# Retimed side work and routing plan in the layer-0 attention loop

A Trainium2 kernel in Tile, reviewed for correctness before it was run.

## The reference

~~~python
import numpy as np
import jax
import jax.numpy as jnp
def _softmax(x, axis=-1):
    return jax.nn.softmax(x, axis=axis)
def _gelu(x):
    return jax.nn.gelu(x, approximate=True)
def _silu(x):
    return jax.nn.silu(x)
def _sigmoid(x):
    return jax.nn.sigmoid(x)
def _layernorm(x, axis=-1, eps=1e-05):
    m = jnp.mean(x, axis=axis, keepdims=True)
    v = jnp.var(x, axis=axis, keepdims=True)
    return (x - m) / jnp.sqrt(v + eps)
def _scatter_add(tgt, idx, src, axis=0):
    return tgt.at[idx].add(src)
def _segment_sum(src, seg, n):
    return jax.ops.segment_sum(src, seg, n)
kernel_name = 'mk_xattn_ffn_d2_seqx_r4_7c2863'
def setup_inputs(seed: int=0):
    np.random.seed(seed)
    _w = jnp.asarray
    def _rec_inputs():
        import jax
        import jax.numpy as jnp
        _rk = jax.random.key(seed)
        x = -0.0003929 + 0.9999 * jax.random.normal(jax.random.fold_in(_rk, 1), (8, 256, 256), jnp.float32)
        _lenS = 256 - jax.random.randint(jax.random.fold_in(_rk, 7), (8,), 0, max(1, 256 // 4) + 1, jnp.int32)
        _lenS2 = 256 - jax.random.randint(jax.random.fold_in(_rk, 8), (8,), 0, max(1, 256 // 4) + 1, jnp.int32)
        _ctx_768P = jax.random.normal(jax.random.fold_in(_rk, 11), (8, 16, 192), jnp.float32)
        _ctx_768c = jax.random.dirichlet(jax.random.fold_in(_rk, 511), 0.3 * jnp.ones((16,), jnp.float32), (8, 256))
        _ctx_768t = jnp.einsum('bsk,bkd->bsd', _ctx_768c, _ctx_768P)
        _ctx_768t = _ctx_768t * jax.lax.rsqrt(jnp.mean(jnp.square(_ctx_768t)) + 1e-12) * 0.953939
        ctx_768 = 0.00095986 + 0.999812 * (_ctx_768t + 0.3 * jax.random.normal(jax.random.fold_in(_rk, 611), (8, 256, 192), jnp.float32))
        _validS = jnp.arange(256)[None, :] < _lenS[:, None]
        _validS2 = jnp.arange(256)[None, :] < _lenS2[:, None]
        _causal = jnp.tril(jnp.ones((256, 256), dtype=bool))
        mask_BxS2_bf1 = jnp.ones((8, 256), dtype=bool)
        return (x, ctx_768, mask_BxS2_bf1)
    x, ctx_768, mask_BxS2_bf1 = _rec_inputs()
    def _L0_xattn_setup():
        import jax, jax.numpy as jnp
        import numpy as np
        DIM = 256
        CTX_DIM = 192
        HEADS = 16
        key = jax.random.key(seed)
        ks = jax.random.split(key, 7)
        B, N, M = (4, 1024, 64)
        x = jax.random.normal(ks[0], (B, N, DIM), dtype=jnp.float32)
        context = jax.random.normal(ks[1], (B, M, CTX_DIM), dtype=jnp.float32)
        context_mask = jnp.ones((B, M), dtype=bool)
        s_d = 1.0 / np.sqrt(DIM)
        s_c = 1.0 / np.sqrt(CTX_DIM)
        Wq = jax.random.normal(ks[2], (DIM, DIM), dtype=jnp.float32) * s_d
        Wk = jax.random.normal(ks[3], (CTX_DIM, DIM), dtype=jnp.float32) * s_c
        Wv = jax.random.normal(ks[4], (CTX_DIM, DIM), dtype=jnp.float32) * s_c
        Wo = jax.random.normal(ks[5], (DIM, DIM), dtype=jnp.float32) * s_d
        return {'x': x, 'context': context, 'context_mask': context_mask, 'Wq': Wq, 'Wk': Wk, 'Wv': Wv, 'Wo': Wo}
    _L0_xattn_all = _L0_xattn_setup()
    _L0_xattn_in = {k: v for k, v in _L0_xattn_all.items() if k in ('Wq', 'Wk', 'Wv', 'Wo')}
    del _L0_xattn_all
    def _L0_ffn_setup():
        import jax, jax.numpy as jnp
        import numpy as np
        B, SEQ, DIM = (2, 1024, 256)
        E, S = (8, 128)
        HID = 4 * DIM
        SCALE = DIM ** 0.5
        def rmsnorm(x, gamma):
            n = jnp.linalg.norm(x, axis=-1, keepdims=True)
            return x / jnp.maximum(n, 1e-12) * SCALE * gamma
        key = jax.random.key(seed)
        ks = jax.random.split(key, 4)
        w_init = lambda k, shape: jax.random.normal(k, shape, dtype=jnp.float32) * 0.02
        return {'x': jax.random.normal(ks[0], (B, SEQ, DIM), dtype=jnp.float32), 'norm_gamma': jnp.ones((DIM,), jnp.float32), 'slot_norm_gamma': jnp.ones((DIM,), jnp.float32), 'slot_embeds': jax.random.normal(ks[1], (E, S, DIM), dtype=jnp.float32), 'w1': w_init(ks[2], (E, DIM, HID)), 'b1': jnp.zeros((E, HID), jnp.float32), 'w2': w_init(ks[3], (E, HID, DIM)), 'b2': jnp.zeros((E, DIM), jnp.float32)}
    _L0_ffn_all = _L0_ffn_setup()
    _L0_ffn_in = {k: v for k, v in _L0_ffn_all.items() if k in ('norm_gamma', 'slot_norm_gamma', 'slot_embeds', 'w1', 'b1', 'w2', 'b2')}
    del _L0_ffn_all
    def _L1_xattn_setup():
        import jax, jax.numpy as jnp
        import numpy as np
        N_HEADS = 16
        D_HEAD = 64
        key = jax.random.key(seed)
        ks = jax.random.split(key, 7)
        B, SQ, SKV = (2, 512, 512)
        D_MODEL, D_COND, D_ATTN = (256, 192, N_HEADS * D_HEAD)
        return {'x': jax.random.normal(ks[0], (B, SQ, D_MODEL), jnp.float32), 'cond': jax.random.normal(ks[1], (B, SKV, D_COND), jnp.float32), 'w_q': jax.random.normal(ks[2], (D_MODEL, D_ATTN), jnp.float32) * D_MODEL ** (-0.5), 'w_k': jax.random.normal(ks[3], (D_COND, D_ATTN), jnp.float32) * D_COND ** (-0.5), 'w_v': jax.random.normal(ks[4], (D_COND, D_ATTN), jnp.float32) * D_COND ** (-0.5), 'w_out': jax.random.normal(ks[5], (D_ATTN, D_MODEL), jnp.float32) * D_ATTN ** (-0.5), 'b_out': jnp.zeros((D_MODEL,), jnp.float32)}
    _L1_xattn_all = _L1_xattn_setup()
    _L1_xattn_in = {k: v for k, v in _L1_xattn_all.items() if k in ('w_q', 'w_k', 'w_v', 'w_out', 'b_out')}
    del _L1_xattn_all
    def _L1_ffn_setup():
        import jax, jax.numpy as jnp
        import numpy as np
        DIM = 256
        def _reference_tuple_inner(x, W_r, W_k, W_v, mu_r, mu_k):
            B, T, C = x.shape
            x_prev = jnp.concatenate([jnp.zeros((B, 1, C), x.dtype), x[:, :-1, :]], axis=1)
            xr = mu_r * x + (1.0 - mu_r) * x_prev
            xk = mu_k * x + (1.0 - mu_k) * x_prev
            r = jax.nn.sigmoid(jnp.einsum('btc,dc->btd', xr, W_r))
            k = jnp.einsum('btc,dc->btd', xk, W_k)
            k_act = jnp.square(jax.nn.relu(k))
            out = r * jnp.einsum('btc,dc->btd', k_act, W_v)
            new_state = x[:, -1, :]
            return (out, new_state)
        key = jax.random.key(seed)
        ks = jax.random.split(key, 6)
        B, T, C = (8, 512, DIM)
        x = jax.random.normal(ks[0], (B, T, C), dtype=jnp.float32)
        s = 1.0 / np.sqrt(C)
        W_r = jax.random.uniform(ks[1], (C, C), jnp.float32, -s, s)
        W_k = jax.random.uniform(ks[2], (C, C), jnp.float32, -s, s)
        W_v = jax.random.uniform(ks[3], (C, C), jnp.float32, -s, s)
        mu_r = jax.random.uniform(ks[4], (C,), jnp.float32)
        mu_k = jax.random.uniform(ks[5], (C,), jnp.float32)
        return {'x': x, 'W_r': W_r, 'W_k': W_k, 'W_v': W_v, 'mu_r': mu_r, 'mu_k': mu_k}
    _L1_ffn_all = _L1_ffn_setup()
    _L1_ffn_in = {k: v for k, v in _L1_ffn_all.items() if k in ('W_r', 'W_k', 'W_v', 'mu_r', 'mu_k')}
    del _L1_ffn_all
    return {'x': x, 'ctx_768': ctx_768, 'mask_BxS2_bf1': mask_BxS2_bf1, 'L0_xattn_Wq': _L0_xattn_in['Wq'], 'L0_xattn_Wk': _L0_xattn_in['Wk'], 'L0_xattn_Wv': _L0_xattn_in['Wv'], 'L0_xattn_Wo': _L0_xattn_in['Wo'], 'L0_ffn_norm_gamma': _L0_ffn_in['norm_gamma'], 'L0_ffn_slot_norm_gamma': _L0_ffn_in['slot_norm_gamma'], 'L0_ffn_slot_embeds': _L0_ffn_in['slot_embeds'], 'L0_ffn_w1': _L0_ffn_in['w1'], 'L0_ffn_b1': _L0_ffn_in['b1'], 'L0_ffn_w2': _L0_ffn_in['w2'], 'L0_ffn_b2': _L0_ffn_in['b2'], 'L1_xattn_w_q': _L1_xattn_in['w_q'], 'L1_xattn_w_k': _L1_xattn_in['w_k'], 'L1_xattn_w_v': _L1_xattn_in['w_v'], 'L1_xattn_w_out': _L1_xattn_in['w_out'], 'L1_xattn_b_out': _L1_xattn_in['b_out'], 'L1_ffn_W_r': _L1_ffn_in['W_r'], 'L1_ffn_W_k': _L1_ffn_in['W_k'], 'L1_ffn_W_v': _L1_ffn_in['W_v'], 'L1_ffn_mu_r': _L1_ffn_in['mu_r'], 'L1_ffn_mu_k': _L1_ffn_in['mu_k']}
def reference(x, ctx_768, mask_BxS2_bf1, L0_xattn_Wq, L0_xattn_Wk, L0_xattn_Wv, L0_xattn_Wo, L0_ffn_norm_gamma, L0_ffn_slot_norm_gamma, L0_ffn_slot_embeds, L0_ffn_w1, L0_ffn_b1, L0_ffn_w2, L0_ffn_b2, L1_xattn_w_q, L1_xattn_w_k, L1_xattn_w_v, L1_xattn_w_out, L1_xattn_b_out, L1_ffn_W_r, L1_ffn_W_k, L1_ffn_W_v, L1_ffn_mu_r, L1_ffn_mu_k):
    import jax
    import jax.numpy as jnp
    def _L0_xattn_ref(x, context, context_mask, Wq, Wk, Wv, Wo):
        import jax, jax.numpy as jnp
        import numpy as np
        DIM = 256
        CTX_DIM = 192
        HEADS = 16
        B, N, _ = x.shape
        M = context.shape[1]
        hd = DIM // HEADS
        scale = hd ** (-0.5)
        q = (x @ Wq).reshape(B, N, HEADS, hd).transpose(0, 2, 1, 3)
        k = (context @ Wk).reshape(B, M, HEADS, hd).transpose(0, 2, 1, 3)
        v = (context @ Wv).reshape(B, M, HEADS, hd).transpose(0, 2, 1, 3)
        scores = jnp.einsum('bhid,bhjd->bhij', q, k) * scale
        max_neg = -jnp.finfo(scores.dtype).max
        scores = jnp.where(context_mask[:, None, None, :], scores, max_neg)
        attn = jax.nn.softmax(scores, axis=-1)
        out = jnp.einsum('bhij,bhjd->bhid', attn, v)
        out = out.transpose(0, 2, 1, 3).reshape(B, N, DIM)
        return out @ Wo
    def _L0_ffn_ref(x, norm_gamma, slot_norm_gamma, slot_embeds, w1, b1, w2, b2):
        import jax, jax.numpy as jnp
        import numpy as np
        B, SEQ, DIM = (2, 1024, 256)
        E, S = (8, 128)
        HID = 4 * DIM
        SCALE = DIM ** 0.5
        def rmsnorm(x, gamma):
            n = jnp.linalg.norm(x, axis=-1, keepdims=True)
            return x / jnp.maximum(n, 1e-12) * SCALE * gamma
        xn = rmsnorm(x, norm_gamma)
        sn = rmsnorm(slot_embeds, slot_norm_gamma)
        logits = jnp.einsum('bnd,esd->bnes', xn, sn)
        dispatch = jax.nn.softmax(logits, axis=1)
        b, n, e, s = logits.shape
        combine = jax.nn.softmax(logits.reshape(b, n, e * s), axis=-1)
        slots = jnp.einsum('bnd,bnes->besd', xn, dispatch)
        h = jnp.einsum('besd,edh->besh', slots, w1) + b1[None, :, None, :]
        h = jax.nn.gelu(h, approximate=False)
        eo = jnp.einsum('besh,ehd->besd', h, w2) + b2[None, :, None, :]
        eo = eo.reshape(b, e * s, DIM)
        out = jnp.einsum('bmd,bnm->bnd', eo, combine)
        return out
    def _L1_xattn_ref(x, cond, w_q, w_k, w_v, w_out, b_out):
        import jax, jax.numpy as jnp
        import numpy as np
        N_HEADS = 16
        D_HEAD = 64
        B, SQ, _ = x.shape
        SKV = cond.shape[1]
        scale = D_HEAD ** (-0.5)
        q = (x @ w_q).reshape(B, SQ, N_HEADS, D_HEAD)
        k = (cond @ w_k).reshape(B, SKV, N_HEADS, D_HEAD)
        v = (cond @ w_v).reshape(B, SKV, N_HEADS, D_HEAD)
        attn = jnp.einsum('bqhd,bkhd->bhqk', q, k) * scale
        attn = jax.nn.softmax(attn, axis=-1)
        out = jnp.einsum('bhqk,bkhd->bqhd', attn, v).reshape(B, SQ, N_HEADS * D_HEAD)
        return out @ w_out + b_out
    def _L1_ffn_ref(x, W_r, W_k, W_v, mu_r, mu_k):
        import jax, jax.numpy as jnp
        import numpy as np
        DIM = 256
        def _reference_tuple_inner(x, W_r, W_k, W_v, mu_r, mu_k):
            B, T, C = x.shape
            x_prev = jnp.concatenate([jnp.zeros((B, 1, C), x.dtype), x[:, :-1, :]], axis=1)
            xr = mu_r * x + (1.0 - mu_r) * x_prev
            xk = mu_k * x + (1.0 - mu_k) * x_prev
            r = jax.nn.sigmoid(jnp.einsum('btc,dc->btd', xr, W_r))
            k = jnp.einsum('btc,dc->btd', xk, W_k)
            k_act = jnp.square(jax.nn.relu(k))
            out = r * jnp.einsum('btc,dc->btd', k_act, W_v)
            new_state = x[:, -1, :]
            return (out, new_state)
        return _reference_tuple_inner(x, W_r, W_k, W_v, mu_r, mu_k)[0]
    x = x + _L0_xattn_ref(_layernorm(x, axis=-1), ctx_768, mask_BxS2_bf1, L0_xattn_Wq, L0_xattn_Wk, L0_xattn_Wv, L0_xattn_Wo)
    x = x + _L0_ffn_ref(_layernorm(x, axis=-1), L0_ffn_norm_gamma, L0_ffn_slot_norm_gamma, L0_ffn_slot_embeds, L0_ffn_w1, L0_ffn_b1, L0_ffn_w2, L0_ffn_b2)
    x = x + _L1_xattn_ref(_layernorm(x, axis=-1), ctx_768, L1_xattn_w_q, L1_xattn_w_k, L1_xattn_w_v, L1_xattn_w_out, L1_xattn_b_out)
    x = x + _L1_ffn_ref(_layernorm(x, axis=-1), L1_ffn_W_r, L1_ffn_W_k, L1_ffn_W_v, L1_ffn_mu_r, L1_ffn_mu_k)
    return x
_drawn_inputs = setup_inputs
def setup_inputs(seed=0):
    import zlib
    import numpy as np
    out = dict(_drawn_inputs(seed))
    spreads = {'L0_ffn_norm_gamma': (1.0, 0.2),
     'L0_ffn_slot_norm_gamma': (1.0, 0.2),
     'L0_ffn_b1': (0.0, 0.277),
     'L0_ffn_b2': (0.0, 0.1),
     'L1_xattn_b_out': (0.0, 0.1)}
    factors = {'L1_ffn_W_r': 3.291, 'L1_ffn_mu_r': 8.0}
    for name, (base, spread) in spreads.items():
        noise = np.random.default_rng([zlib.crc32(name.encode()), seed]).standard_normal(out[name].shape)
        drawn = base * np.exp(spread * noise) if base else spread * noise
        out[name] = jnp.asarray(drawn.astype(out[name].dtype))
    for name, factor in factors.items():
        out[name] = (out[name] * factor).astype(out[name].dtype)
    return out
~~~

## The kernel before

This version deadlocked:

~~~text
DeadlockException: Deadlock detected!
Tile sn_2_1227 (needed by I-1228, InstTensorScalarPtr from kernel.py::246) is waiting for a slot of tag 'xh' of pool 'work' (bufs=3); all of that tag's slots are held by sn_1_968, xh_l0_5_944, xh_l0_6_1203.
Tile QT0_4_802 (needed by I-808, InstActivation from kernel.py::333) is waiting for a slot of tag 'QT' of pool 'p0' (bufs=3); all of that tag's slots are held by QT0_1_342, QT0_2_427, QT0_3_608.
Tile k0_2_0_1_832 (needed by I-834, InstMatmult from kernel.py::58) is waiting for a slot of tag 'mm' of pool 'ps' (bufs=3); all of that tag's slots are held by k0_2_0_0_831, nm_2_0_824, q0_4_0_803.
If the tiles on a line above must be live at the same time, raise bufs= for their tag or give some of them another tag.
  line 1232, in kernel: with _tile.TileContext(nc) as tc:
~~~

Parts that the change does not touch are left out, as marked.

~~~python
from contextlib import ExitStack
import concourse.bass as bass
import concourse.tile as tile
from concourse import mybir
from concourse.masks import make_identity
from concourse._compat import with_exitstack
F32 = mybir.dt.float32
U8 = mybir.dt.uint8
AF = mybir.ActivationFunctionType
ALU = mybir.AluOpType
AX = mybir.AxisListType
P = 128
B, S, D, C = 8, 256, 256, 192
NT = B * S // P
H = 16
HD0, HD1 = 16, 64
DA = H * HD1
E, SL, HID = 8, 128, 1024
BIG = float(2.0**100)
EPS = 1e-5
def run_grouped(steps, background, pieces, order, size=2):
    background = list(background)
# ... lines 23 to 50 left out
def kernel_body(ctx: ExitStack, tc: tile.TileContext, a: dict, out: bass.AP):
    nc = tc.nc
    const = ctx.enter_context(tc.tile_pool(name="const", bufs=1))
    stat = ctx.enter_context(tc.tile_pool(name="stat", bufs=2))
    work = ctx.enter_context(tc.tile_pool(name="work", bufs=2))
    ps = ctx.enter_context(tc.tile_pool(name="ps", bufs=1, space=bass.MemoryType.PSUM))
# ... lines 57 to 62 left out
    def ps_big(name):
        return ps.tile([P, 1024], F32, tag="big", bufs=2, name=name)
    def ps_mm(name):
        return ps.tile([P, 512], F32, tag="mm", bufs=3, name=name)
    def ps_o(name):
        return ps.tile([P, 512], F32, tag="o", bufs=1, name=name)
    moe_stats = {}
    x_sb = const.tile([P, NT, D], F32, name="x_sb")
    ctx0T = const.tile([P, B * S], F32, name="ctx0T")
    ctx1T = const.tile([P, B * S], F32, name="ctx1T")
    ident = const.tile([P, P], F32, name="ident")
    gam = const.tile([P, 2], F32, name="gam")
    sgam = const.tile([P, 2], F32, name="sgam")
    b1 = const.tile([P, E, HID // P], F32, name="b1")
    anyk = const.tile([P, B], F32, name="anyk")
    epsb = const.tile([P, 1], F32, name="epsb")
# ... lines 79 to 85 left out
    def ln_half(half, name):
        mv = stat.tile([P, 8, 2], F32, tag="mv", name=f"mv_{name}")
        for i in range(8):
            st = stat.tile([P, 6], F32, tag="bst", bufs=4, name=f"bst_{name}_{i}")
            nc.vector.bn_stats(st, x_sb[:, half * 8 + i, :])
            nc.vector.bn_aggr(mv[:, i, :], st)
        rstd = stat.tile([P, 8], F32, tag="rstd", name=f"rstd_{name}")
# ... lines 93 to 95 left out
    def ln_pair(p, name):
        mv = stat.tile([P, 4, 2], F32, tag="mvp", bufs=4, name=f"mvp_{name}")
        for i in range(4):
            st = stat.tile([P, 6], F32, tag="bst", bufs=4, name=f"bst_{name}_{i}")
            nc.vector.bn_stats(st, x_sb[:, 4 * p + i, :])
            nc.vector.bn_aggr(mv[:, i, :], st)
        rstd = stat.tile([P, 4], F32, tag="rstdp", bufs=4, name=f"rstdp_{name}")
# ... lines 103 to 105 left out
    def moe_scales(groups):
        got = []
        for g in groups:
            mv = stat.tile([P, 4, 2], F32, tag="mvp", bufs=4, name=f"mvp_moe_{g}")
            for i in range(4):
                st = stat.tile([P, 6], F32, tag="bst", bufs=4, name=f"bst_moe_{g}_{i}")
                nc.vector.bn_stats(st, x_sb[:, 4 * g + i, :])
                nc.vector.bn_aggr(mv[:, i, :], st)
            roots = stat.tile([P, 2, 4], F32, tag="roots", bufs=3, name=f"roots_{g}")
# ... lines 115 to 120 left out
        for g, (mv, roots) in zip(groups, got):
            scl = stat.tile([P, 4], F32, tag="scl", bufs=3, name=f"scl_{g}")
            rstd = stat.tile([P, 4], F32, tag="rstdm", bufs=3, name=f"rstdm_{g}")
# ... lines 124 to 129 left out
    def normed(b, mv, scl, name, of=8):
        xh = work.tile([P, 2, D], F32, tag="xh", bufs=3, name=f"xh_{name}_{b}")
# ... lines 132 to 151 left out
    snT = moe_pool.enter_context(tc.tile_pool(name="snp", bufs=1)).tile(
        [P, 2, E * SL], F32, name="snT"
    )
    pr = moe_pool.enter_context(tc.tile_pool(name="pr", bufs=1, side="right"))
    def moe_tiles(pool, i):
        return dict(
            CT=pool.tile([P, 2, E, S], F32, name=f"CT_{i}"),
            slots=[pool.tile([P, 512], F32, name=f"slots_{i}_{e}") for e in range(E)],
            w1=pool.tile([P, 2, HID], F32, name=f"w1_{i}"),
            w2=pool.tile([P, HID // P, D], F32, name=f"w2_{i}"),
            b2=pool.tile([P, D], F32, name=f"b2_{i}"),
# ... lines 163 to 168 left out
    with ExitStack() as l0:
        w0 = l0.enter_context(tc.tile_pool(name="w0", bufs=1))
        p0 = l0.enter_context(tc.tile_pool(name="p0", bufs=2))
# ... lines 172 to 176 left out
        wk = w0.tile([P, 2, 512], F32, name="wk")
# ... lines 178 to 182 left out
        maskb = w0.tile([P, B * S], U8, name="maskb")
        nc.scalar.dma_start(maskb, a["mask"].partition_broadcast(P))
        cq = w0.tile([P, 1], F32, name="cq")
        nc.scalar.dma_start(cq, a["cq"])
        wq = w0.tile([P, 2, 512], F32, name="wq")
        nc.scalar.dma_start(wq, a["wq0"].rearrange("(c p) f -> p c f", p=P))
        wv = w0.tile([P, 2, D], F32, name="wv")
# ... lines 190 to 196 left out
        wo = w0.tile([P, 2, D], F32, name="wo")
# ... lines 198 to 203 left out
        se = w0.tile([P, E, D], F32, name="se")
# ... lines 205 to 211 left out
        krows = w0.tile([P, B * S], F32, name="krows")
        kscale = stat.tile([P, B], F32, tag="kscale", bufs=1, name="kscale")
        kshift = stat.tile([P, B], F32, tag="kshift", bufs=1, name="kshift")
        ones = stat.tile([P, 1], F32, tag="kones", bufs=1, name="kones")
# ... lines 216 to 229 left out
        qscale = stat.tile([P, B], F32, tag="qscale", bufs=1, name="qscale")
        nc.vector.tensor_scalar(qscale, anyk, HD0**-0.5, None, ALU.mult)
        ssq = stat.tile([P, E], F32, tag="ssq", bufs=1, name="ssq")
        def slot_sum(e):
            sq = work.tile([P, 2, D], F32, tag="xh", bufs=3, name=f"sq_{e}")
# ... lines 235 to 241 left out
        def slot_piece(e2):
            sn = work.tile([P, 2, D], F32, tag="xh", bufs=3, name=f"sn_{e2}")
# ... lines 244 to 257 left out
        Vs = [w0.tile([P, 2, H, 32], F32, name=f"V0_{i}") for i in range(2)]
# ... lines 259 to 261 left out
        NMs = [w0.tile([P, 2, 4, P], F32, name=f"NM0_{i}") for i in range(2)]
        for m in NMs:
            nc.gpsimd.memset(m, 0.0)
        tos = []
        def keys0(p, t2):
            if t2 == 0:
                KT = p0.tile([P, 4, 512], F32, tag="KT", bufs=2, name=f"KT0_{p}")
                tos[2 * p]["KT"] = tos[2 * p + 1]["KT"] = KT
            KT = tos[2 * p]["KT"]
            tok = slice(512 * p, 512 * (p + 1))
# ... lines 272 to 290 left out
        def values0(b):
            V = tos[b]["V"] = Vs[b % 2]
# ... lines 293 to 313 left out
        def tokens0(b):
            xT = tos[b]["xT"] = p0.tile([P, 2, S], F32, tag="xT", bufs=2, name=f"xT0_{b}")
# ... lines 316 to 318 left out
        def queries0(b, t2):
            if t2 == 0:
                tos[b]["QT"] = p0.tile([P, 4, S], F32, tag="QT", bufs=3, name=f"QT0_{b}")
            pq = ps_mm(f"q0_{b}_{t2}").rearrange("p (t n) -> p t n", t=2)
            for i in range(2):
                t = 2 * t2 + i
                for c in range(2):
                    matmul(
                        pq[:, i, :],
                        lhsT=wq[:, c, t * P : (t + 1) * P],
                        rhs=tos[b]["xT"][:, c, :],
                        start=(c == 0),
                        stop=(c == 1),
                    )
            nc.scalar.activation(
                tos[b]["QT"][:, 2 * t2 : 2 * t2 + 2, :],
                pq,
                AF.Identity,
# ... lines 337 to 339 left out
        def scores(q, k):
# ... lines 341 to 345 left out
            if k:
                b, t, kc = k
                for j in range(4):
                    r = slice(32 * j, 32 * j + HD0 + 2)
                    matmul(
                        sc[j // 2][:, j % 2, 1, :],
                        lhsT=tos[b]["KT"][r, t, b % 2 * S + kc * P : b % 2 * S + (kc + 1) * P],
                        rhs=tos[b]["QT"][r, t, :],
                        start=True,
                        stop=True,
                    )
            if q:
                b, t, qb = q
                for j in range(4):
                    r = slice(32 * j, 32 * j + HD0 + 1)
                    matmul(
                        sc[j // 2][:, j % 2, 0, :],
                        lhsT=tos[b]["QT"][r, t, qb * P : (qb + 1) * P],
                        rhs=tos[b]["KT"][r, t, b % 2 * S : (b % 2 + 1) * S],
                        start=True,
                        stop=True,
                    )
            if k:
                ex = p0.tile([P, 4, S], F32, tag="ex", bufs=6, name="ex_" + "_".join(map(str, k)))
                tos[k[0]][f"ex{k[1]}{k[2]}"] = ex
            for i in range(2):
                if q:
                    nc.vector.tensor_reduce(
                        NMs[(2 * b + t // 2) % 2][
                            :, qb, t, HD0 + 1 + 64 * i : 64 * i + 64 : 32
                        ],
                        sc[i][:, :, 0, :],
                        AX.X,
                        ALU.max,
                        negate=True,
                    )
                if k:
                    tc.keep_in_program_order(
                        nc.scalar.activation(
                            ex[:, 2 - 2 * i : 4 - 2 * i, :], sc[1 - i][:, :, 1, :], AF.Exp
                        )
                    )
        def pair_maxima(b, t2, to):
            pt = ps_mm(f"nm_{b}_{t2}").rearrange("p (t q) -> p t q", t=2)
            nm = NMs[(2 * b + t2) % 2]
            for i in range(2):
                for qb in range(2):
                    transpose(pt[:, i, qb * P : (qb + 1) * P], nm[:, qb, 2 * t2 + i, :])
            qt = to["QT"][:, 2 * t2 : 2 * t2 + 2, :]
            tc.keep_in_program_order(nc.vector.tensor_tensor(qt, pt, qt, ALU.add))
        def values(b, t2, to):
            po = ps_o(f"o_{b}_{t2}").rearrange("p (t q) -> p t q", t=2)
            for i in range(2):
                t = 2 * t2 + i
                for kc in range(2):
                    for j in range(4):
                        matmul(
                            po[32 * j : 32 * j + 32, i, :],
                            lhsT=to["V"][:, kc, 4 * t + j, :],
                            rhs=to[f"ex{t}{kc}"][:, j, :],
                            start=(kc == 0),
                            stop=(kc == 1),
                        )
            if t2 == 0:
                to["ot"] = p0.tile([P, 2, S], F32, tag="ot", bufs=2, name=f"ot_{b}")
            zt = p0.tile([P, 2, 8, 32], F32, tag="zt", bufs=1, name=f"zt_{b}_{t2}")
            zs = p0.tile([P, 8, 2, HD0], F32, tag="zs", bufs=2, name=f"zs_{b}_{t2}")
            rz = stat.tile([P, 2, 8], F32, tag="rz0", bufs=2, name=f"rz_{b}_{t2}")
            nc.vector.transpose(
                zt.rearrange("p i s c -> p (i s c)"), po.rearrange("p t q -> p (t q)")
            )
            nc.vector.reciprocal(rz, zt[:, :, :, HD0])
            nc.gpsimd.tensor_tensor(
                zs,
                zt[:, :, :, 0:HD0].rearrange("p i s d -> p s i d"),
                rz.rearrange("p i s -> p s i").unsqueeze(3).to_broadcast([P, 8, 2, HD0]),
                ALU.mult,
            )
            def turn_back():
                tc.keep_in_program_order(
                    nc.vector.transpose(to["ot"][:, t2, :], zs.rearrange("p s i d -> p (s i d)"))
                )
            return turn_back
        def project(b, qb, to):
            if qb == 0:
                to["po"] = ps_mm(f"po_{b}").rearrange("p (q d) -> p q d", q=2)
            for t in range(2):
                matmul(
                    to["po"][:, qb, :],
                    lhsT=to["ot"][:, t, qb * P : (qb + 1) * P],
                    rhs=wo[:, t, :],
                    start=(t == 0),
                    stop=(t == 1),
                )
            if qb == 1:
                nc.vector.tensor_tensor(
                    x_sb[:, 2 * b : 2 * b + 2, :],
                    to["po"],
                    x_sb[:, 2 * b : 2 * b + 2, :],
                    ALU.add,
                )
        whole = {}
        def at(h, f):
            whole.setdefault(h, []).append(f)
        stats0 = [ln_pair(0, "l0_0")]
        tos += [{} for b in range(B)]
        keys0(0, 0)()
        tokens0(0)
        queries0(0, 0)
        at(0, lambda: keys0(0, 1))
        at(1, lambda: queries0(0, 1))
        at(1, lambda: tokens0(1))
        at(2, lambda: values0(0))
        at(3, lambda: queries0(1, 0))
        at(5, lambda: queries0(1, 1))
        at(9, lambda: values0(1))
        for p in range(1, 4):
            h, b = 16 * (p - 1), 2 * p
            for f, k in zip(
                (lambda b=b: tokens0(b), lambda b=b: queries0(b, 0), lambda b=b: queries0(b, 1)),
                (0, 3, 5) if h else (5, 6, 7),
            ):
                at(h + k, f)
            at(h + 2, lambda p=p: key_rows(p))
            at(h + 4, lambda p=p: keys0(p, 0))
            at(h + 15, lambda b=b: values0(b))
            at(h + 23, lambda b=b: values0(b + 1))
            at(h + 8, lambda b=b: tokens0(b + 1))
            at(h + 13, lambda b=b: queries0(b + 1, 0))
            at(h + 12, lambda p=p: keys0(p, 1))
            at(h + 15, lambda b=b: queries0(b + 1, 1))
        stats0 += [ln_pair(p, f"l0_{p}") for p in range(1, 4)]
        for e in range(E):
            at(1 + e // 2, lambda e=e: slot_sum(e))
        at(5, slot_scale)
        at(26, lambda: moe_scales([0]))
        at(60, lambda: moe_scales([1, 2]))
        for e2 in range(4):
            at(17 + 8 * e2, lambda e2=e2: slot_piece(e2))
        for b in range(B):
            for qb in range(2):
                at(8 * b + 17, lambda b=b, qb=qb: project(b, qb, tos[b]))
        lgs = [[se[:, 4 * t + 2 * m : 4 * t + 2 * m + 2, :] for m in range(2)] for t in range(2)]
        lgs = [[v.rearrange("p e d -> p (e d)") for v in u] for u in lgs]
        ems = [krows[:, 0:1024], krows[:, 1024:2048], wk.rearrange("p c f -> p (c f)")]
        dt = wq
        set0 = moe_sets[0]
        rzn0 = stat.tile([P, 4], F32, tag="rzn", bufs=2, name="rzn_0")
        turn_of_em = [0]
        def next_em():
            turn_of_em[0] += 1
            return ems[turn_of_em[0] % 3]
        def routing0(b):
            st = {}
            def prepare():
                mv, scl = moe_stats[0]
                st["xh"] = normed(b, mv, scl, "moe", of=4)
                pt = transposed(st["xh"], f"xm_{b}", transpose)
                st["xnT"] = p0.tile([P, 2, S], F32, tag="xT", bufs=2, name=f"xnT_{b}")
                for c in range(2):
                    nc.vector.tensor_scalar(
                        st["xnT"][:, c, :], pt[:, c, :], gam[:, c : c + 1], None, ALU.mult
                    )
            def by_token(t, m):
                if m == 0:
                    st["nm"] = stat.tile([P, 4], F32, tag="nm", bufs=4, name=f"nmn_{b}_{t}")
                nm = st["nm"]
                pl = ps_mm(f"ln_{b}_{t}_{m}")
                for c in range(2):
                    matmul(
                        pl,
                        lhsT=st["xnT"][:, c, t * P : (t + 1) * P],
                        rhs=snT[:, c, m * 512 : (m + 1) * 512],
                        start=(c == 0),
                        stop=(c == 1),
                    )
                nc.vector.tensor_reduce(nm[:, m : m + 1], pl, AX.X, ALU.max, negate=True)
                nc.scalar.copy(lgs[t][m], pl)
                if m == 1:
                    nc.vector.tensor_tensor(nm[:, 2:3], nm[:, 0:1], nm[:, 1:2], ALU.min)
                    en = st[f"en{t}"] = next_em()
                    z = stat.tile([P, 4], F32, tag="zm", bufs=4, name=f"zn_{b}_{t}")
                    for i in range(2):
                        nc.scalar.activation(
                            en[:, i * 512 : (i + 1) * 512],
                            lgs[t][i],
                            AF.Exp,
                            bias=nm[:, 2:3],
                            accum_out=z[:, i : i + 1],
                        )
                    nc.vector.tensor_tensor(z[:, 2:3], z[:, 0:1], z[:, 1:2], ALU.add)
                    nc.vector.reciprocal(rzn0[:, 2 * b + t : 2 * b + t + 1], z[:, 2:3])
            def turn_token(t):
                for m in range(2):
                    pt = ps_mm(f"ptn_{b}_{t}_{m}")
                    for i in range(4):
                        e = 4 * m + i
                        transpose(
                            pt[:, i * P : (i + 1) * P], st[f"en{t}"][:, e * P : (e + 1) * P]
                        )
                    nc.vector.tensor_copy(
                        set0["CT"][:, b, 4 * m : 4 * m + 4, t * P : (t + 1) * P],
                        pt.rearrange("p (e n) -> p e n", e=4),
                    )
            def by_slot(q):
                es = st[f"es{q}"] = next_em().rearrange("p (i n) -> p i n", i=4)
                nm = stat.tile([P, 4], F32, tag="nm", bufs=4, name=f"nms_{b}_{q}")
                z = stat.tile([P, 4], F32, tag="zm", bufs=4, name=f"zs_{b}_{q}")
                for h in range(2):
                    pl = ps_mm(f"ls_{b}_{q}_{h}").rearrange("p (i n) -> p i n", i=2)
                    for i in range(2):
                        k = 2 * h + i
                        for t in range(2):
                            transpose(
                                pl[:, i, t * P : (t + 1) * P],
                                lgs[t][q][:, k * P : (k + 1) * P],
                            )
                    ks = slice(2 * h, 2 * h + 2)
                    nc.vector.tensor_reduce(nm[:, ks], pl, AX.X, ALU.max, negate=True)
                    for i in range(2):
                        k = 2 * h + i
                        nc.scalar.activation(
                            es[:, k, :],
                            pl[:, i, :],
                            AF.Exp,
                            bias=nm[:, k : k + 1],
                            accum_out=z[:, k : k + 1],
                        )
                nc.vector.reciprocal(z, z)
                nc.gpsimd.tensor_tensor(
                    es, es, z.unsqueeze(2).to_broadcast([P, 4, S]), ALU.mult
                )
            def turn_slot(q):
                for t in range(2):
                    pt = ps_mm(f"pts_{b}_{q}_{t}")
                    for i in range(4):
                        transpose(
                            pt[:, i * P : (i + 1) * P],
                            st[f"es{q}"][:, i, t * P : (t + 1) * P],
                        )
                    nc.scalar.copy(dt[:, t, :], pt)
            def fill(q, c):
                pf = ps_mm(f"pf_{b}_{q}_{c}")
                for t in range(2):
                    matmul(
                        pf,
                        lhsT=st["xh"][:, t, c * P : (c + 1) * P],
                        rhs=dt[:, t, :],
                        start=(t == 0),
                        stop=(t == 1),
                    )
                for i in range(4):
                    nc.vector.tensor_scalar(
                        set0["slots"][4 * q + i][:, (2 * c + b) * SL : (2 * c + b + 1) * SL],
                        pf[:, i * P : (i + 1) * P],
                        gam[:, c : c + 1],
                        None,
                        ALU.mult,
                    )
            return prepare, by_token, turn_token, by_slot, turn_slot, fill
        for b, plan in enumerate(
            (
                "P47 T48.00 T51.01 T52.10 T53.11 U54.0 U55.1 S55.0 S56.1 D57.0 F59.00 F60.01 "
                "D62.1 F64.10 F66.11",
                "P58 T61.00 T63.01 T65.10 T67.11 U67.0 S68.0 U69.1 S69.1 D70.0 F71.00 F72.01 "
                "D73.1 F74.10 F74.11",
            )
        ):
            does = dict(zip("PTUSDF", routing0(b)))
            for step in plan.split():
                when, _, args = step[1:].partition(".")
                at(int(when), lambda f=does[step[0]], args=args: f(*map(int, args)))
        at(50, lambda: load_expert(set0, 0))
        turn_back, halves = None, []
        for h in range(8 * B + 11):
            q, k = [
                (i // 8, i % 8 // 2, i % 2) if 0 <= i < 8 * B else None for i in (h, h - 6)
            ]
            if q or k:
                scores(q, k)
            if turn_back:
                turn_back()
                turn_back = None
            for f in halves:
                f()
            k = h - 4
            if k % 4 == 0 and 0 <= k < 8 * B:
                pair_maxima(k // 8, k % 8 // 4, tos[k // 8])
            halves = [g for g in [f() for f in whole.get(h, ())] if g]
            k = h - 10
            if k % 4 == 0 and 0 <= k < 8 * B:
                turn_back = values(k // 8, k % 8 // 4, tos[k // 8])
    xat_stats = {}
    with ExitStack() as l0f:
        pm = l0f.enter_context(tc.tile_pool(name="pm", bufs=2))
        moe_sets.append(moe_tiles(l0f.enter_context(tc.tile_pool(name="po", bufs=1)), 1))
        def routing(g):
            CT = moe_sets[g % 2]["CT"]
            rzn = stat.tile([P, 4], F32, tag="rzn", bufs=2, name=f"rzn_{g}")
            slots = moe_sets[g % 2]["slots"]
            mv, scl = moe_stats[g]
            steps = []
            for bl in range(2):
                b = 2 * g + bl
                st = {}
                def prepare(b=b, st=st):
                    st["xh"] = normed(b, mv, scl, "moe", of=4)
                    pt = transposed(st["xh"], f"xm_{b}")
                    xnT = pm.tile([P, 2, S], F32, tag="xnT", name=f"xnT_{b}")
                    for c in range(2):
                        nc.vector.tensor_scalar(
                            xnT[:, c, :], pt[:, c, :], gam[:, c : c + 1], None, ALU.mult
                        )
                    st["xnT"] = xnT
                def by_token(t, b=b, bl=bl, st=st):
                    pl = ps_big(f"ln_{b}_{t}")
                    for m in range(2):
                        for c in range(2):
                            nc.tensor.matmul(
                                pl[:, m * 512 : (m + 1) * 512],
                                lhsT=st["xnT"][:, c, t * P : (t + 1) * P],
                                rhs=snT[:, c, m * 512 : (m + 1) * 512],
                                start=(c == 0),
                                stop=(c == 1),
                            )
                    nm = stat.tile([P, 4], F32, tag="nm", bufs=4, name=f"nmn_{b}_{t}")
                    nc.vector.tensor_reduce(nm[:, 0:1], pl, AX.X, ALU.max, negate=True)
                    en = pm.tile([P, 1024], F32, tag="em", bufs=4, name=f"en_{b}_{t}")
                    z = stat.tile([P, 4], F32, tag="zm", bufs=4, name=f"zn_{b}_{t}")
                    nc.scalar.activation(
                        en, pl, AF.Exp, bias=nm[:, 0:1], accum_out=z[:, 0:1]
                    )
                    nc.vector.reciprocal(rzn[:, 2 * bl + t : 2 * bl + t + 1], z[:, 0:1])
                    st[f"en{t}"] = en
                    for m in range(2):
                        lg = pm.tile([P, 512], F32, tag="lg", bufs=6, name=f"lg_{b}_{t}_{m}")
                        nc.vector.tensor_copy(lg, pl[:, m * 512 : (m + 1) * 512])
                        st[f"lg{t}{m}"] = lg
                def turn_token(t, b=b, bl=bl, st=st):
                    for m in range(2):
                        pt = ps_mm(f"ptn_{b}_{t}_{m}")
                        for i in range(4):
                            e = 4 * m + i
                            nc.tensor.transpose(
                                pt[:, i * P : (i + 1) * P],
                                st[f"en{t}"][:, e * P : (e + 1) * P],
                                ident,
                            )
                        nc.vector.tensor_copy(
                            CT[:, bl, 4 * m : 4 * m + 4, t * P : (t + 1) * P],
                            pt.rearrange("p (e n) -> p e n", e=4),
                        )
                def by_slot(q, b=b, st=st):
                    pl = ps_big(f"ls_{b}_{q}").rearrange("p (i n) -> p i n", i=4)
                    for i in range(4):
                        for t in range(2):
                            nc.tensor.transpose(
                                pl[:, i, t * P : (t + 1) * P],
                                st[f"lg{t}{q}"][:, i * P : (i + 1) * P],
                                ident,
                            )
                    nm = stat.tile([P, 4], F32, tag="nm", bufs=4, name=f"nms_{b}_{q}")
                    nc.vector.tensor_reduce(nm, pl, AX.X, ALU.max, negate=True)
                    es = pm.tile([P, 1024], F32, tag="em", bufs=4, name=f"es_{b}_{q}")
                    es = es.rearrange("p (i n) -> p i n", i=4)
                    z = stat.tile([P, 4], F32, tag="zm", bufs=4, name=f"zs_{b}_{q}")
                    for i in range(4):
                        nc.scalar.activation(
                            es[:, i, :],
                            pl[:, i, :],
                            AF.Exp,
                            bias=nm[:, i : i + 1],
                            accum_out=z[:, i : i + 1],
# ... lines 719 to 724 left out
                def turn_slot(q, b=b, st=st):
                    dt = pm.tile([P, 2, 512], F32, tag="dt", bufs=2, name=f"dt_{b}_{q}")
# ... lines 727 to 774 left out
        def experts(g):
            slots = moe_sets[g % 2]["slots"]
            eos, cur = [], {}
            def up(e, hc):
# ... lines 779 to 795 left out
                ht = pm.tile([P, 256], F32, tag="ht", bufs=14, name=f"ht_{g}_{e}_{hc}")
# ... lines 797 to 853 left out
        for g in range(4):
# ... lines 855 to 857 left out
            if g < 3:
                if g == 2:
                    moe_scales([3])
                pieces, CT, rzn = routing(g + 1)
                side += pieces
# ... lines 863 to 873 left out
    with ExitStack() as l1:
        w1p = l1.enter_context(tc.tile_pool(name="w1p", bufs=1))
        p1 = l1.enter_context(tc.tile_pool(name="p1", bufs=2))
        wq = w1p.tile([P, 2, DA], F32, name="wq1")
        nc.sync.dma_start(wq, a["wq1"].rearrange("(c p) f -> p c f", p=P))
        wk = w1p.tile([P, 2, DA], F32, name="wk1")
# ... lines 880 to 882 left out
        wv = w1p.tile([P, 2, DA], F32, name="wv1")
# ... lines 884 to 886 left out
        wo = w1p.tile([P, DA // P, D], F32, name="wo1")
        nc.sync.dma_start(wo, a["wo1"].rearrange("(c p) f -> p c f", p=P))
        bo = w1p.tile([P, D], F32, name="bo1")
        nc.sync.dma_start(bo, a["bo1"].partition_broadcast(P))
        def keys(p, t2):
            if t2 == 0:
                for b in (2 * p, 2 * p + 1):
                    projs[b][0]["KT"] = (
                        p1.tile([P, 8, 512], F32, tag="KT", bufs=2, name=f"KT1_{p}")
                        if b == 2 * p
                        else projs[b - 1][0]["KT"]
                    )
            KT = projs[2 * p][0]["KT"]
# ... lines 900 to 915 left out
        def proj1(b):
            to = {}
            def xt_piece():
                mv, rstd = xat_stats[b // 2]
                pt = transposed(normed(b, mv, rstd, "l1", of=4), f"x1_{b}", transpose)
                to["xT"] = p1.tile([P, 2, S], F32, tag="xT", bufs=1, name=f"xT1_{b}")
# ... lines 922 to 926 left out
            def q_piece(t2):
                if t2 == 0:
                    to["QT"] = p1.tile([P, 8, S], F32, tag="QT", bufs=2, name=f"QT1_{b}")
# ... lines 930 to 943 left out
            def values_of(u):
                if u == 0:
                    to["V"] = p1.tile([P, 2, DA], F32, tag="V", bufs=2, name=f"V1_{b}")
# ... lines 947 to 972 left out
        def steps1(b, to):
            steps = []
            blk = {}
            for t in range(8):
                tag = f"1_{b}_{t}"
                st = {}
                def scores(t=t, tag=tag, st=st):
                    sc = ps_big(f"sc_{tag}").rearrange("p (h q k) -> p h q k", h=2, q=2)
                    for qb in range(2):
                        for i in range(2):
                            r = slice(64 * i, 64 * i + 64)
                            matmul(
                                sc[:, i, qb, :],
                                lhsT=to["QT"][r, t, qb * P : (qb + 1) * P],
                                rhs=to["KT"][r, t, b % 2 * S : (b % 2 + 1) * S],
                                start=True,
                                stop=True,
                            )
                    nm = stat.tile([P, 2, 2], F32, tag="nm1", bufs=4, name=f"nm_{tag}")
                    nc.vector.tensor_reduce(nm, sc, AX.X, ALU.max, negate=True)
                    ex = p1.tile([P, 2, 2, S], F32, tag="ex", bufs=6, name=f"ex_{tag}")
                    z = stat.tile([P, 2, 2], F32, tag="z1", bufs=4, name=f"z_{tag}")
                    for qb in range(2):
                        for i in range(2):
                            nc.scalar.activation(
                                ex[:, i, qb, :],
                                sc[:, i, qb, :],
                                AF.Exp,
                                bias=nm[:, i, qb : qb + 1],
                                accum_out=z[:, i, qb : qb + 1],
                            )
                    st["ex"], st["z"] = ex, z
                def norm(tag=tag, st=st):
                    rz = stat.tile([P, 2, 2], F32, tag="rz1", bufs=4, name=f"rz_{tag}")
# ... lines 1007 to 1014 left out
                def transposes(tag=tag, st=st):
                    et = p1.tile([P, 2, 2, S], F32, tag="et", bufs=4, name=f"et_{tag}")
                    for i in range(2):
                        pt = ps_mm(f"pe_{tag}_{i}").rearrange("p (c q) -> p c q", c=2)
                        for qb in range(2):
                            for c in range(2):
                                transpose(
                                    pt[:, c, qb * P : (qb + 1) * P],
                                    st["ex"][:, i, qb, c * P : (c + 1) * P])
                        nc.vector.tensor_copy(et[:, i, :, :], pt)
                    st["et"] = et
                def values(t=t, tag=tag, st=st):
                    if t == 0:
                        blk["ot"] = p1.tile([P, 8, S], F32, tag="ot", bufs=2, name=f"ot_{tag}")
# ... lines 1029 to 1040 left out
                    if t % 2 == 1:
                        nc.scalar.copy(blk["ot"][:, t - 1 : t + 1, :], blk["o"])
                def project(tag=tag):
                    po = ps_mm(f"po_{tag}").rearrange("p (q d) -> p q d", q=2)
                    for qb in range(2):
                        for c in range(8):
                            matmul(
                                po[:, qb, :],
                                lhsT=blk["ot"][:, c, qb * P : (qb + 1) * P],
                                rhs=wo[:, c, :],
                                start=(c == 0),
# ... lines 1052 to 1059 left out
                steps.append(
                    [normed_scores, transposes, values] + ([project] if t == 7 else [])
                )
            return steps
# ... lines 1064 to 1066 left out
        def stage(k, n):
            for step in groups[n] if 0 <= n < len(groups) else ():
                if k < len(step):
                    step[k]()
# ... lines 1071 to 1093 left out
    with ExitStack() as l1f:
        wf = l1f.enter_context(tc.tile_pool(name="wf", bufs=1))
        pf_ = l1f.enter_context(tc.tile_pool(name="pf", bufs=2))
        wts = {}
        for n in ("wrT", "wkT", "wvT"):
            wts[n] = wf.tile([P, 2, D], F32, name=f"sb_{n}")
            nc.sync.dma_start(wts[n], a[n].rearrange("(c p) f -> p c f", p=P))
        mu = wf.tile([P, 4], F32, name="mu")
        nc.sync.dma_start(mu[:, 0:2], a["mu_r"])
        nc.sync.dma_start(mu[:, 2:4], a["mu_k"])
        omu = wf.tile([P, 4], F32, name="omu")
# ... lines 1105 to 1107 left out
        for b in range(B):
            st = {}
            def mix(b=b, st=st):
                mv, rstd = ffn_stats[b // 4]
                pt = transposed(normed(b, mv, rstd, "ffn"), f"xf_{b}")
                yT = pf_.tile([P, 2, S + 1], F32, tag="yT", name=f"yT_{b}")
                nc.gpsimd.memset(yT[:, :, 0:1], 0.0)
                nc.vector.tensor_copy(yT[:, :, 1 : S + 1], pt)
                for k, n in enumerate(("r", "k")):
                    m = pf_.tile([P, 2, S], F32, tag=f"x{n}", name=f"x{n}_{b}")
# ... lines 1118 to 1131 left out
            def keys(b=b, st=st):
# ... lines 1133 to 1142 left out
                ka = pf_.tile([P, 512], F32, tag="ka", name=f"ka_{b}")
# ... lines 1144 to 1156 left out
                r = pf_.tile([P, 512], F32, tag="rs", name=f"rs_{b}")
                nc.scalar.activation(r, pr, AF.Sigmoid)
                st["rs"] = r
            def values(b=b, st=st):
# ... lines 1161 to 1170 left out
                y = pf_.tile([P, 2, D], F32, tag="y", name=f"y_{b}")
# ... lines 1172 to 1219 left out
def kernel(**inputs):
# ... lines 1221 to 1225 left out
    for name, v in _layout(inputs).items():
        arrays[f"in_{name}_dram"] = v
        aps[name] = nc.dram_tensor(
            f"in_{name}_dram", v.shape, mybir.dt.from_np(v.dtype), kind="ExternalInput"
        ).ap()
    out = nc.dram_tensor("out_0_dram", (B * S, D), F32, kind="ExternalOutput").ap()
# ... lines 1232 to 1236 left out
~~~

## The change

The previous version deadlocked because a new query tile was requested while all three `QT` slots were still live. This version moves the later `queries0` calls to steps where the oldest query tile has had its last read. It also respaces `values0`, `project`, `moe_scales` and the two first-group routing plans around them, so that PSUM `mm` slots and engine work are spread more evenly over the software-pipelined steps. The arithmetic and the tiles are meant to stay the same.

~~~diff
--- before.py
+++ after.py
@@ -462,30 +462,30 @@
         for p in range(1, 4):
             h, b = 16 * (p - 1), 2 * p
             for f, k in zip(
                 (lambda b=b: tokens0(b), lambda b=b: queries0(b, 0), lambda b=b: queries0(b, 1)),
-                (0, 3, 5) if h else (5, 6, 7),
+                (0, 5, 7) if h else (5, 6, 7),
             ):
                 at(h + k, f)
             at(h + 2, lambda p=p: key_rows(p))
             at(h + 4, lambda p=p: keys0(p, 0))
-            at(h + 15, lambda b=b: values0(b))
-            at(h + 23, lambda b=b: values0(b + 1))
             at(h + 8, lambda b=b: tokens0(b + 1))
+            at(h + 12, lambda p=p: keys0(p, 1))
             at(h + 13, lambda b=b: queries0(b + 1, 0))
-            at(h + 12, lambda p=p: keys0(p, 1))
             at(h + 15, lambda b=b: queries0(b + 1, 1))
+            at(h + 17, lambda b=b: values0(b))
+            at(h + 25, lambda b=b: values0(b + 1))
         stats0 += [ln_pair(p, f"l0_{p}") for p in range(1, 4)]
         for e in range(E):
             at(1 + e // 2, lambda e=e: slot_sum(e))
         at(5, slot_scale)
-        at(26, lambda: moe_scales([0]))
-        at(60, lambda: moe_scales([1, 2]))
+        at(28, lambda: moe_scales([0]))
+        at(61, lambda: moe_scales([1, 2]))
         for e2 in range(4):
             at(17 + 8 * e2, lambda e2=e2: slot_piece(e2))
         for b in range(B):
             for qb in range(2):
-                at(8 * b + 17, lambda b=b, qb=qb: project(b, qb, tos[b]))
+                at(8 * b + 19, lambda b=b, qb=qb: project(b, qb, tos[b]))
         lgs = [[se[:, 4 * t + 2 * m : 4 * t + 2 * m + 2, :] for m in range(2)] for t in range(2)]
         lgs = [[v.rearrange("p e d -> p (e d)") for v in u] for u in lgs]
         ems = [krows[:, 0:1024], krows[:, 1024:2048], wk.rearrange("p c f -> p (c f)")]
         dt = wq
@@ -604,12 +604,12 @@
                     )
             return prepare, by_token, turn_token, by_slot, turn_slot, fill
         for b, plan in enumerate(
             (
-                "P47 T48.00 T51.01 T52.10 T53.11 U54.0 U55.1 S55.0 S56.1 D57.0 F59.00 F60.01 "
-                "D62.1 F64.10 F66.11",
-                "P58 T61.00 T63.01 T65.10 T67.11 U67.0 S68.0 U69.1 S69.1 D70.0 F71.00 F72.01 "
-                "D73.1 F74.10 F74.11",
+                "P47 T48.00 T49.01 U51.0 T52.10 T53.11 S54.0 U55.1 S55.1 D56.0 F57.00 F57.01 "
+                "D58.1 F60.10 F61.11",
+                "P59 T63.00 T64.01 T65.10 U66.0 T68.11 S68.0 U69.1 S69.1 D70.0 F71.00 F72.01 "
+                "D73.1 F74.10 F75.11",
             )
         ):
             does = dict(zip("PTUSDF", routing0(b)))
             for step in plan.split():
~~~

## The check

The check is the build for the chip, then a run in the instruction-level simulator with its race detector on. The run must end, and the outputs must be finite and agree with the reference within bounds. The ways it can end:

A. it passes
B. a data race: two accesses to the same memory (SBUF, PSUM or DRAM) that nothing orders, a PSUM bank conflict among them
C. a semaphore race: a wait that different increments can meet, or an increment or clear that is not ordered with a wait and can change what the wait sees
D. deadlock or hang: instructions wait on each other for ever, whether the build finds the cycle, the simulator stops, or the run times out
E. NaN or inf turns up in an output or on the way
F. wrong values: finite, but they differ from the reference by more than the check allows
G. a read of memory that was never written or still holds another tile's data, or an access out of bounds
H. the build refuses the kernel: no space, an operand or instruction that the hardware rules do not allow, or a check of the builder such as low-precision accumulation
I. the chip stops the program with an error

## The review, before the run

**QT (bufs=3), the old deadlock.** `QT_b` has its last read in the key-side scores at step 8b+13. `queries0(4,0)` moves from step 19 to 21, and `QT_1` is last read at 21. `scores(q, k)` is emitted before `whole.get(h)`, so the release comes first. `QT_3`, `QT_5`, `QT_6` and `QT_7` start at 13, 29, 37 and 45, matching the last reads of `QT_0`, `QT_2`, `QT_3` and `QT_4`. This cycle is gone.

**Other slots, in program order.**
- `xT` (2): `xT_6` at 32 follows `queries0(4,1)` at 23. `xnT_0` at 47 follows `queries0(6,1)` at 39. Safe.
- `ot` (2): `project(b)` at 8b+19 precedes the first write of `ot_{b+2}` at 8b+27. Safe.
- `mm` (3): the tile numbers in the old message suggest `keys0` holds two tiles until the next step's `halves`. Other users, as far as shown, drain one tile at once. Safe.
- `KT` (2): `KT_2` must follow the scores of step 21. That works if the evacuation sits in the half run after those scores. The body is left out, so a small deadlock risk remains.
- `xh` (3): two long-lived `moe` tiles at the end. Safe.

If every slot request follows its release in program order, ordering constraints in that same direction cannot close a cycle.

**Reused buffers.**
- `V`: `values0(b)` at 8b+1 follows the read by `values(b-2,1)` at 8b-2 and precedes `values(b,0)` at 8b+10. Safe.
- `ems`: `en0`, `en1`, `es0`, `es1` take indices 1, 2, 0, 1 for batch 0 and 2, 0, 1, 2 for batch 1. Each earlier occupant is read by its `U` or `D` step first. Safe.
- `lgs` in `se`: written from 48, after `slot_piece(3)` at 41. `dt` in `wq`: written from 56, after `queries0(7,1)` at 47. Safe.
- Statistics: `moe_scales([0])` at 28 follows `project(1)` at 27. `moe_scales([1, 2])` at 61 follows `project(5)` at 59. Safe.

**Step numbers against the trip count: the least trustworthy place.** The loop is `for h in range(8 * B + 11):` with B = 8, so h runs from 0 to 74. Work is fetched only by `whole.get(h, ())`, and nothing drains leftovers. Two entries now land on 75:
- `at(8 * b + 19, ... project(...))` gives 56 + 19 = 75 for b = 7. Both halves used to run at 73. Batch 7 loses its layer-0 attention residual, a finite error.
- `F75.11` is `fill(1, 1)` of batch 1, previously at 74. It is never called.

The second omission is worse. `fill(q, c)` writes `set0["slots"][4 * q + i][:, (2 * c + b) * SL : (2 * c + b + 1) * SL]`. With q = 1, c = 1, b = 1, that is columns 384:512 of `slots_0_4` to `slots_0_7`. No other shown code writes them before group 0 is consumed.

These tiles are in pool `pr`, bufs=1, opened before layer 0 on the right side. No earlier tile is seen in that space, so the bytes should be pristine, which the simulator fills with NaN.

`experts(0)` takes `moe_sets[0]["slots"]`. Its up-projection must contract both 128-channel chunks, so from expert 4 on, the batch-1 columns become NaN. They pass through the activation and the down-projection into the combine, and reach every token of batch 1.

**Build and races.** Tile shapes, engines and PSUM use (4 + 3 + 1 banks) are unchanged. The tiles receive other writes, so they have slots and the build should go through. A missing write adds no unordered pair.

**How it shows.** The cause is a read of never-written SBUF. With a NaN fill rather than a refusal, the likely first report is a non-finite value at the expert matmul or just after it. A dedicated uninitialised-read report is the main alternative. The finite batch-7 error would only be seen later.

Chances: A 2, B 2, C 1, D 7, E 48, F 4, G 33, H 2, I 1.

Forecast: E

## The result

The version read memory that it had not written, or went out of bounds.

~~~text
RuntimeError: Attempt to read data for sbuf tensor slots_0_4_93 (id: 21) accessed memory that's partially uninitialized
~~~

## The repair

A later version passed the same check. Against the failing version:

~~~diff
--- before.py
+++ after.py
@@ -611,19 +611,19 @@
                 "D73.1 F74.10 F75.11",
             )
         ):
             does = dict(zip("PTUSDF", routing0(b)))
             for step in plan.split():
                 when, _, args = step[1:].partition(".")
                 at(int(when), lambda f=does[step[0]], args=args: f(*map(int, args)))
         at(50, lambda: load_expert(set0, 0))
         turn_back, halves = None, []
-        for h in range(8 * B + 11):
+        for h in range(8 * B + 12):
             q, k = [
                 (i // 8, i % 8 // 2, i % 2) if 0 <= i < 8 * B else None for i in (h, h - 6)
             ]
             if q or k:
                 scores(q, k)
             if turn_back:
                 turn_back()
                 turn_back = None
             for f in halves:
~~~

## Why

The main loop of the failing version is `for h in range(8 * B + 11):`. With B = 8 that is `range(75)`, so `h` takes the values 0 to 74. Side work is filed under a step number by `at(h, f)` and fetched only by `whole.get(h, ())`. Nothing shown runs what is left in `whole` after the loop, and nothing checks that every key was reached.

The change moved two kinds of work onto step 75.

- `F75.11` in the second plan is `fill(1, 1)` of batch 1. It was `F74.11` before.
- `at(8 * b + 19, lambda b=b, qb=qb: project(b, qb, tos[b]))` gives 56 + 19 = 75 for b = 7, for both values of `qb`. Before, it was 56 + 17 = 73.

Both are registered and never called. No instruction is emitted for them, so the builder has nothing to refuse.

The message follows from the first. `fill(q, c)` writes `set0["slots"][4 * q + i][:, (2 * c + b) * SL : (2 * c + b + 1) * SL]` for i = 0 to 3. With q = 1 the tiles are `slots_0_4` to `slots_0_7`. Each has four blocks of 128 columns:

- block 0 (c = 0, b = 0) is written by `F60.10` of batch 0;
- block 1 (c = 0, b = 1) is written by `F74.10` of batch 1;
- block 2 (c = 1, b = 0) is written by `F61.11` of batch 0;
- block 3 (c = 1, b = 1), columns 384:512, belongs to `F75.11` and has no writer.

`slots_0_4` is the first of the four tiles with the hole. Three of its four blocks are written, which fits "partially uninitialized". `slots_0_0` to `slots_0_3` are complete, because `F71.00` and `F72.01` still run.

The repair changes one line, `for h in range(8 * B + 12):`, so that `h` reaches 75. The last trip does little else. For h = 75 both `scores` arguments are None, since 75 and 69 are not below 64. `pair_maxima` would need 71 below 64, and `values` would need 65 below 64. The trip therefore issues `project(7, 0)`, `project(7, 1)` and `fill(1, 1)`, plus any second half left over from step 74.

This is a cure and not a silenced check. The missing writes are emitted, and the lost residual of batch 7 returns with them. The plan line `F75.11` stands unchanged in the repaired version.

The new steps for `queries0`, `values0` and `moe_scales` have nothing to do with this fault, since all of them land inside the old range. The retimed schedule no longer ends in the earlier build deadlock.

Moving `F75.11` back to 74 and batch 7's `project` to a step of at most 74, but not before that batch's last `turn_back` at 71, would also put the work back inside the range; that is not run.

Two things stay open. The message does not name the reading instruction; `experts(0)`, which takes `moe_sets[0]["slots"]`, is the likely one. The wrong values for batch 7 were never observed, because the run stopped first.

## On a chip

Yes, by the code: the columns 384:512 of `slots_0_4` to `slots_0_7` would hold whatever bytes were in SBUF, so the results of experts 4 to 7 for batch 1 would be computed from those bytes and be wrong, and batch 7 would lose its layer-0 attention residual whatever the memory held. Nothing shown says what unwritten SBUF holds on a chip, so whether the first error would be NaN, finite or small is open.

## The review in hindsight

The review named the cause exactly. It compared the largest step numbers with the trip count, found both entries on 75, and worked out columns 384:512 of `slots_0_4` to `slots_0_7`. It still forecast E and gave G a chance of 33.

The step that went wrong is: "With a NaN fill rather than a refusal, the likely first report is a non-finite value at the expert matmul or just after it." It held it likelier that the bad bytes would first flow through arithmetic and be caught as a value, and named a report of the uninitialised read only as the main alternative.

The run shows a check on the read itself, which names the tensor before any result exists. The order of events pointed that way: the hole is in an operand, and the operand is read before the instruction can produce a non-finite result. When a tile with no writer for some columns is read directly, a check on reads can object before any check on results.

The slot counts for `QT`, `xT`, `ot` and `mm` agree with the outcome, since this version ran instead of deadlocking. The remaining doubt about `KT` did not come true.

## What to carry to other kernels

When work is filed under step numbers and fetched inside a loop, compare the largest step number with the last trip after every retiming, including numbers computed from a loop variable such as `8 * b + 19`. A step past the end can be dropped without a build error, as here, where the tiles receive other writes, so an assertion that every key was consumed costs little. For each dropped step, list the blocks of the destination tile and who writes each one: in this run the block with no writer was reported at the read, and not as a NaN in a result.
